# A change to a kernel

A Trainium2 kernel in Tile for eight cores. Each change is traced through the code before it is run; then its result is given, and at the end why.

## The inputs

The reference program's inputs, by name, type and shape, before any split over the cores:

~~~text
L0_attn_x: bfloat16 [8, 1024, 256]
L0_attn_W_kv_down: bfloat16 [256, 128]
L0_attn_W_k_up: bfloat16 [128, 256]
L0_attn_W_v_up: bfloat16 [128, 256]
L0_attn_W_q: bfloat16 [256, 256]
L0_attn_W_q_rope: bfloat16 [256, 32]
L0_attn_W_k_rope: bfloat16 [128, 32]
L0_attn_W_o: bfloat16 [256, 256]
L0_ffn_wqkv: bfloat16 [2, 256, 1536]
L0_ffn_q_scale: bfloat16 [2, 64]
L0_ffn_k_scale: bfloat16 [2, 64]
L0_ffn_wo: bfloat16 [2, 512, 256]
L0_ffn_ln_g: bfloat16 [2, 256]
L0_ffn_ln_b: bfloat16 [2, 256]
L0_ffn_w1: bfloat16 [2, 256, 1364]
L0_ffn_b1: bfloat16 [2, 1364]
L0_ffn_w2: bfloat16 [2, 682, 256]
L0_ffn_b2: bfloat16 [2, 256]
~~~

## The kernel

This version passes the check below.

~~~python
import math
from contextlib import ExitStack
import numpy as np
import ml_dtypes
from concourse import mybir
import concourse.bass as bass
from concourse.libnrt import logical_to_physical_core_id, get_dma_mask_from_physical, PhysicalAddress
BF = mybir.dt.bfloat16
F32 = mybir.dt.float32
I32 = mybir.dt.int32
A = mybir.ActivationFunctionType
O = mybir.AluOpType
AX = mybir.AxisListType
PSUM = bass.MemoryType.PSUM
NBLK, W, D = 8, 1024, 256
NC_ = 4
C = 256
HT = 114
HID = 682
LNS = 40
S1S = 1.0 / math.sqrt(48.0)
NEGBIG = -3.0e38
SAFE_BOUND = 60.0
LNSET = "natural_log_exp_and_others"
NOSYNC = mybir.DependencyInfo(mybir.DependencyClass.NoSync, mybir.DependencyReason.DATA)
def input_shard_spec():
    return {"L0_attn_x": (("core_a", "core_b", "hbm"), None, None)}
def _bf(a):
    return np.ascontiguousarray(a.astype(ml_dtypes.bfloat16))
CM_ID, CM_SH, CM_CA, CM_EB, CM_QE, CM_RE, CM_S4, CM_N = 0, 128, 256, 384, 512, 544, 576, 704
def _consts():
    t = np.arange(W, dtype=np.float64)
    inv = 1.0 / 10000.0 ** (np.arange(0, 32, 2) / 32.0)
    fr = np.outer(inv, t)
    c16, s16 = np.cos(fr), np.sin(fr)
    rope = np.stack([np.concatenate([c16] * 4, 0), np.concatenate([s16] * 4, 0)], 1)
    half = np.arange(0, 64, 2, dtype=np.float64)
    inv = 1.0 / 10000.0 ** (half / 64.0)
    fr = np.outer(inv, t)
    base = (half + 0.4 * 64) / (1.4 * 64)
    sc = base[:, None] ** ((t[None, :] - W // 2) / 64.0)
    c, s = np.cos(fr), np.sin(fr)
    xp = np.stack([c * sc, s * sc, c / sc, s / sc], 1)
    xp = np.concatenate([xp] * 4, 0)
    cm = np.zeros((128, CM_N), np.float64)
    cm[:, CM_ID:CM_ID + 128] = np.eye(128)
    cm[:, CM_SH:CM_SH + 128] = np.eye(128, k=1)
    cm[127, CM_CA] = 1.0
    for p in range(128):
        cm[p, CM_EB + 32 * (p // 32):CM_EB + 32 * (p // 32) + 32] = 1.0
    for t_ in range(2):
        for p in range(128):
            cm[p, CM_QE + 16 * t_ + 8 * t_ + p // 16] = 1.0
    cm[0:32, CM_RE:CM_RE + 16] = 1.0
    cm[32:64, CM_RE + 16:CM_RE + 32] = 1.0
    cm[0, CM_S4:CM_S4 + 128] = 1.0
    return _bf(rope), _bf(xp), _bf(cm)
class Act:
    def __init__(self, tc, sc):
        self.tc, self.sc = tc, sc
        self.reset()
    def reset(self):
        self.head, self.seg, self.pending = None, [], False
    def rec(self, r):
        ins = r.ins
        if self.pending and self.seg:
            for i in self.seg:
                self.tc.add_manual_dep(ins, i.name, NOSYNC, reason="act order")
            self.head, self.seg, self.pending = ins, [ins], False
        else:
            self.pending = False
            if self.head is not None:
                self.tc.add_manual_dep(ins, self.head.name, NOSYNC, reason="act order")
            self.seg.append(ins)
        return r
    def fence(self):
        self.pending = True
    def act(self, *a, **k):
        return self.rec(self.sc.activation(*a, **k))
    def copy(self, *a, **k):
        return self.sc.copy(*a, **k)
def kernel(tc, ins, outs):
    nc = tc.nc
    v, g, sc, pe, sy = nc.vector, nc.gpsimd, nc.scalar, nc.tensor, nc.sync
    act = Act(tc, sc)
    out = outs[0]
    pid = nc.partition_id()
    rope_np, xp_np, cm_np = _consts()
    rope_d = nc.inline_tensor(rope_np, name="rope_tab")
    xp_d = nc.inline_tensor(xp_np, name="xpos_tab")
    cm_d = nc.inline_tensor(cm_np, name="cmat")
    es = ExitStack()
    pool = lambda name, bufs, **k: es.enter_context(tc.tile_pool(name=name, bufs=bufs, **k))
    cst = pool("cst", 1)
    psS = pool("psS", 2, space=PSUM)
    psM = pool("psM", 4, space=PSUM)
    def mm(shape=(128, 512), dt=F32, nm="mm"):
        return psM.tile(list(shape), dt, name=nm, tag="mm")
    early = tc.tile_pool(name="early", bufs=1)
    ea = early.__enter__()
    X = cst.tile([128, NBLK, D], BF, name="X")
    xr = ins["L0_attn_x"][0].rearrange("(b p) d -> p b d", p=128)
    cm = cst.tile([128, CM_N], BF, name="cm")
    wkd = ea.tile([128, 2, 128], BF, name="wkd")
    wqr = ea.tile([128, 2, 64], BF, name="wqr")
    wkr = ea.tile([128, 64], BF, name="wkr")
    wq = ea.tile([128, 2, 256], BF, name="wq")
    wku = ea.tile([128, 256], BF, name="wku")
    rope = ea.tile([64, 2, W], BF, name="rope")
    wvu = ea.tile([128, 256], BF, name="wvu")
    qsr = ea.tile([1, 4, 64], BF, name="qsr")
    xp = cst.tile([128, 4, W], BF, name="xp")
    wo0 = cst.tile([128, 2, 256], BF, name="wo_s1")
    b1r = ea.tile([1, 2, 1364], BF, name="b1r")
    b2r = ea.tile([1, 2, 256], BF, name="b2r")
    lgb = ea.tile([4, 256], BF, name="lgb")
    wst, LW = [], [{}, {}]
    wkv_r = [ins["L0_ffn_wqkv"][l].rearrange("(k p) c -> p k c", p=128) for l in range(2)]
    sc.dma_start(out=cm[:], in_=cm_d[:, :])
    sy.dma_start(out=X[:, 0:4], in_=xr[:, 0:4])
    sy.dma_start(out=X[:, 4:8], in_=xr[:, 4:8])
    sc.dma_start(out=wkd[:], in_=ins["L0_attn_W_kv_down"].rearrange("(k p) c -> p k c", p=128))
    sy.dma_start(out=wqr[:, :, 0:32], in_=ins["L0_attn_W_q_rope"].rearrange("(k p) c -> p k c", p=128))
    sy.dma_start(out=wkr[:, 0:32], in_=ins["L0_attn_W_k_rope"][:, :])
    sy.dma_start(out=wku[:], in_=ins["L0_attn_W_k_up"][:, :])
    sy.dma_start(out=wq[:], in_=ins["L0_attn_W_q"].rearrange("(k p) c -> p k c", p=128))
    sy.dma_start(out=rope[:], in_=rope_d[:, :, :])
    sy.dma_start(out=qsr[:, 0:2].rearrange("p l d -> p (l d)"), in_=ins["L0_ffn_q_scale"].rearrange("l d -> (l d)").unsqueeze(0))
    sy.dma_start(out=qsr[:, 2:4].rearrange("p l d -> p (l d)"), in_=ins["L0_ffn_k_scale"].rearrange("l d -> (l d)").unsqueeze(0))
    sy.dma_start(out=xp[:], in_=xp_d[:, :, :])
    sy.dma_start(out=wvu[:], in_=ins["L0_attn_W_v_up"][:, :])
    for l in range(2):
        wst.append(ea.tile([128, 2, 1024], BF, name=f"wst{l}"))
        sy.dma_start(out=wst[l][:], in_=wkv_r[l][:, :, 0:1024])
    sy.dma_start(out=b1r[:].rearrange("p l c -> p (l c)"), in_=ins["L0_ffn_b1"].rearrange("l c -> (l c)").unsqueeze(0))
    sy.dma_start(out=b2r[:].rearrange("p l c -> p (l c)"), in_=ins["L0_ffn_b2"].rearrange("l c -> (l c)").unsqueeze(0))
    sy.dma_start(out=lgb[0:2], in_=ins["L0_ffn_ln_g"][:, :])
    sy.dma_start(out=lgb[2:4], in_=ins["L0_ffn_ln_b"][:, :])
    sy.dma_start(out=wo0[:], in_=ins["L0_attn_W_o"].rearrange("(k p) c -> p k c", p=128))
    for l in range(2):
        d = LW[l]
        d["wv"] = cst.tile([128, 2, 512], BF, name=f"wv{l}")
        sy.dma_start(out=d["wv"][:], in_=wkv_r[l][:, :, 1024:1536])
        d["wo"] = cst.tile([128, 4, 256], BF, name=f"wo{l}")
        sy.dma_start(out=d["wo"][:], in_=ins["L0_ffn_wo"][l].rearrange("(k p) c -> p k c", p=128))
        d["w1"] = cst.tile([128, 2, 1364], BF, name=f"w1{l}")
        sy.dma_start(out=d["w1"][:], in_=ins["L0_ffn_w1"][l].rearrange("(k p) c -> p k c", p=128))
        d["w2"] = cst.tile([HT, 6, 256], BF, name=f"w2{l}")
        sy.dma_start(out=d["w2"][:, 0:5], in_=ins["L0_ffn_w2"][l, 0:5 * HT].rearrange("(k p) c -> p k c", p=HT))
        sy.dma_start(out=d["w2"][0:HID - 5 * HT, 5], in_=ins["L0_ffn_w2"][l, 5 * HT:HID])
    ident = cm[:, CM_ID:CM_ID + 128]
    warm = psS.tile([128, 2, 512], F32, name="warm", tag="S")
    for i in range(14):
        pe.matmul(warm[:, i % 2], lhsT=ident, rhs=cm[:, 0:512], start=True, stop=True)
    act.rec(sc.preload_act_table_set(LNSET))
    epst = cst.tile([128, 3], F32, name="epst")
    g.memset(epst[:, 0:1], 1e-5)
    g.memset(epst[:, 1:2], 0.5 * LNS * math.log(2.0))
    g.memset(epst[:, 2:3], 1e-35)
    ones = cst.tile([1, 256], BF, name="ones")
    g.memset(ones[:], 1.0)
    wqp = cst.tile([128, 2, 4, 128], BF, name="wqp")
    wkp = cst.tile([128, 4, 2, 128], BF, name="wkp")
    g.memset(wqp[:], 0.0)
    g.memset(wkp[:], 0.0)
    va = cst.tile([128, NBLK, 16, 17], BF, name="va")
    g.memset(va[:, :, :, 16:17], 1.0)
    v.tensor_scalar_mul(wqr[:, :, 32:48], wqr[:, :, 16:32], -1.0)
    v.tensor_copy(wqr[:, :, 48:64], wqr[:, :, 0:16])
    v.tensor_scalar_mul(wkr[:, 32:48], wkr[:, 16:32], -1.0)
    v.tensor_copy(wkr[:, 48:64], wkr[:, 0:16])
    def ln_rstd(p, mv, nb, nm):
        r = p.tile([128, nb], F32, name=f"rs{nm}", tag=f"rs{nm}")
        act.act(r[:], mv, A.Ln, bias=epst[:, 0:1])
        act.act(r[:], r[:], A.Exp, scale=-0.5)
        return r
    qsx = ea.tile([1, 4, 2, 4, 32], BF, name="qsx")
    for a in range(4):
        g.tensor_copy(qsx[:, a], qsr[:, a].rearrange("p (h d) -> p h d", h=2).unsqueeze(2).to_broadcast((1, 2, 4, 32)))
    QS = []
    for l in range(2):
        p = mm((128, 4), F32, "prep")
        for qk in range(2):
            for hf in range(2):
                pe.matmul(p[:, 2 * qk + hf:2 * qk + hf + 1],
                          lhsT=qsx[:, 2 * qk + l, hf].rearrange("p r d -> p (r d)"),
                          rhs=ones[:, 0:1], start=True, stop=True)
        qs = cst.tile([128, 8], F32, name=f"qs{l}")
        v.tensor_copy(qs[:, 0:4], p[:])
        v.tensor_scalar_mul(qs[:, 4:8], p[:], -1.0)
        QS.append(qs)
    xT = cst.tile([128, 2, W], BF, name="xT")
    ckv = cst.tile([128, W], BF, name="ckv")
    rp = cst.tile([64, W], BF, name="rp")
    mx = ea.tile([32, 2], F32, name="mx")
    mxk = ea.tile([32, 2], F32, name="mxk")
    for hf4 in range(2):
        cs = slice(512 * hf4, 512 * hf4 + 512)
        st = ea.tile([128, 4, 6], F32, name="st", tag=f"st{hf4}")
        mv = ea.tile([128, 4, 2], F32, name="mv", tag=f"mv{hf4}")
        for b in range(4):
            v.bn_stats(st[:, b], X[:, 4 * hf4 + b])
            v.bn_aggr(mv[:, b], st[:, b])
        r = ln_rstd(ea, mv[:, :, 1], 4, f"a{hf4}")
        xn = ea.tile([128, 4, D], BF, name="xn", tag=f"xn{hf4}")
        p = mm((128, 2, 512), BF, "tp")
        for b in range(4):
            v.tensor_scalar(xn[:, b], X[:, 4 * hf4 + b], mv[:, b, 0:1], r[:, b:b + 1], O.subtract, O.mult)
            for k in range(2):
                pe.transpose(p[:, k, b * 128:(b + 1) * 128], xn[:, b, k * 128:(k + 1) * 128], ident)
        v.tensor_copy(xT[:, :, cs], p[:])
        p = mm()
        for k in range(2):
            pe.matmul(p[:], lhsT=wkd[:, k], rhs=xT[:, k, cs], start=k == 0, stop=k == 1)
        act.copy(ckv[:, cs], p[:])
        rr = psS.tile([128, 2, 512], F32, name="rr", tag="S")
        for hf in range(2):
            for k in range(2):
                pe.matmul(rr[0:32, hf], lhsT=wqr[:, k, 32 * hf:32 * hf + 32], rhs=xT[:, k, cs], start=k == 0, stop=k == 1)
            pe.matmul(rr[32:64, hf], lhsT=wkr[:, 32 * hf:32 * hf + 32], rhs=ckv[:, cs], start=True, stop=True)
        t12 = ea.tile([64, 2, 512], BF, name="t12", tag=f"t12{hf4}")
        v.tensor_mul(t12[:], rr[0:64], rope[:, :, cs])
        v.tensor_add(rp[:, cs], t12[:, 0], t12[:, 1])
        sq = ea.tile([128, 5, 512], BF, name="sq", tag=f"sq{hf4}")
        g.tensor_mul(sq[0:64, 4], rp[:, cs], rp[:, cs])
        for t in range(2):
            p = mm()
            pe.matmul(p[:], lhsT=wku[:, t * 128:(t + 1) * 128], rhs=ckv[:, cs], start=True, stop=True)
            act.act(sq[:, 2 + t], p[:], A.Square)
            p = mm()
            for k in range(2):
                pe.matmul(p[:], lhsT=wq[:, k, t * 128:(t + 1) * 128], rhs=xT[:, k, cs], start=k == 0, stop=k == 1)
            act.act(sq[:, t], p[:], A.Square)
        for i, m_ in ((0, mx), (1, mxk)):
            p = mm((32, 512), F32, "ssq")
            for t in range(2):
                pe.matmul(p[0:16], lhsT=cm[:, CM_QE + 16 * t:CM_QE + 16 * t + 16], rhs=sq[:, 2 * i + t], start=t == 0, stop=False)
            pe.matmul(p[0:16], lhsT=cm[0:64, CM_RE + 16 * i:CM_RE + 16 * i + 16], rhs=sq[0:64, 4], start=False, stop=True)
            v.tensor_reduce(m_[0:16, hf4:hf4 + 1], p[0:16], AX.X, O.max)
    mxb = ea.tile([16, 2], BF, name="mxb")
    v.tensor_tensor(mxb[:, 0:1], mx[0:16, 0:1], mx[0:16, 1:2], O.max)
    v.tensor_tensor(mxb[:, 1:2], mxk[0:16, 0:1], mxk[0:16, 1:2], O.max)
    p = mm((1, 2, 16), F32, "fl")
    for i in range(2):
        pe.matmul(p[:, i], lhsT=mxb[:, i:i + 1], rhs=ident[0:16, 0:16], start=True, stop=True)
    fr = ea.tile([1, 64], F32, name="fr")
    v.tensor_copy(fr[:, 0:32], p[:].rearrange("p a b -> p (a b)"))
    v.tensor_mul(fr[:, 32:48], fr[:, 0:16], fr[:, 16:32])
    v.tensor_reduce(fr[:, 48:49], fr[:, 32:48], AX.X, O.max)
    v.tensor_scalar_mul(fr[:, 48:49], fr[:, 48:49], (S1S / SAFE_BOUND) ** 2)
    qs2 = ea.tile([1, 4, 64], F32, name="qs2")
    g.tensor_mul(qs2[:], qsr[:], qsr[:])
    v.tensor_reduce(fr[:, 49:53], qs2[:], AX.X, O.max)
    v.tensor_mul(fr[:, 53:55], fr[:, 49:51], fr[:, 51:53])
    v.tensor_scalar_mul(fr[:, 53:55], fr[:, 53:55], (8.0 / SAFE_BOUND) ** 2)
    v.tensor_reduce(fr[:, 55:56], fr[:, 53:55], AX.X, O.max)
    v.tensor_tensor(fr[:, 56:57], fr[:, 55:56], fr[:, 48:49], O.max)
    flag = cst.tile([1, 1], I32, name="flag")
    v.tensor_scalar(flag[:], fr[:, 56:57], 1.0, None, O.is_gt)
    for b in range(0, NBLK, 2):
        p = mm((128, 2, 256))
        for i in range(2):
            pe.matmul(p[:, i], lhsT=ckv[:, (b + i) * 128:(b + i + 1) * 128], rhs=wvu[:], start=True, stop=True)
        v.tensor_copy(va[:, b:b + 2, :, 0:16], p[:].rearrange("p b (h d) -> p b h d", d=16))
    for e in range(2):
        for k in range(2):
            v.tensor_copy(wqp[:, k, :, 64 * e:64 * e + 32], wq[:, k].rearrange("p (t e d) -> p e t d", e=2, d=32)[:, e])
        for m in range(2):
            v.tensor_copy(wkp[:, :, m, 64 * e + 16 * m:64 * e + 16 * m + 16],
                          wku[:].rearrange("p (t e m d) -> p e m t d", e=2, m=2, d=16)[:, e, m])
    for l in range(2):
        d = LW[l]
        d["wp"] = cst.tile([128, 2, 2, 2, 2, 128], BF, name=f"wp{l}")
        for k in range(2):
            for qk in range(2):
                for gr in range(2):
                    c0 = qk * 512 + gr * 256
                    v.tensor_copy(d["wp"][:, k, qk, gr].rearrange("p a (h x) -> p a h x", x=32),
                                  wst[l][:, k, c0:c0 + 256].rearrange("p (h a x) -> p a h x", a=2, x=32))
        p = mm((128, 12), F32, "prep")
        b1 = cst.tile([128, 12], F32, name=f"b1{l}")
        for m in range(12):
            c0 = (m // 6) * HID + (m % 6) * HT
            sz = HT if m % 6 < 5 else HID - 5 * HT
            pe.matmul(p[0:sz, m:m + 1], lhsT=b1r[:, l, c0:c0 + sz], rhs=ones[:, 0:1], start=True, stop=True)
        for m0 in (0, 6):
            z = HID - 5 * HT
            v.tensor_copy(b1[0:HT, m0:m0 + 5], p[0:HT, m0:m0 + 5])
            v.tensor_copy(b1[0:z, m0 + 5:m0 + 6], p[0:z, m0 + 5:m0 + 6])
        d["b1"] = b1
    p = mm((128, 2, 4), BF, "prep")
    for k in range(2):
        pe.transpose(p[:, k], lgb[:, k * 128:(k + 1) * 128], ident[0:4, 0:4])
    gb = cst.tile([128, 2, 4], F32, name="gb")
    v.tensor_copy(gb[:], p[:])
    p = mm((128, 2, 256), F32, "prep")
    pe.matmul(p[:].rearrange("p a b -> p (a b)"), lhsT=ones[:, 0:128], rhs=b2r[:].rearrange("p l c -> p (l c)"), start=True, stop=True)
    b2b = cst.tile([128, 2, 256], BF, name="b2b")
    act.copy(b2b[:], p[:])
    early.__exit__(None, None, None)
    ka = cst.tile([128, 4, 2, W], BF, name="ka")
    Y = cst.tile([128, NBLK, D], BF, name="Y")
    X1 = X
    wk = pool("wk", 1, reuse_waits="tile")
    w2p = pool("w2p", 2, reuse_waits="tile")
    w3p = pool("w3p", 4, reuse_waits="tile")
    pp1 = pool("pp1", 10, reuse_waits="tile")
    pp2 = pool("pp2", 6, reuse_waits="tile")
    land = nc.dram_tensor("land", [2, 8, 128, 4 * D], BF)
    CH = [{}, {}]
    safe = [False]
    DONE = set()
    QA = {}
    QB = [cst.tile([128, 4, 2, C], BF, name=f"qb{i}") for i in range(2)]
    for i in range(2):
        g.memset(QB[i][0:64, :, 1], 0.0)
        g.memset(QB[i][64:128, :, 0], 0.0)
    def s1q(c):
        cs = slice(C * c, C * c + C)
        qa = QB[c % 2]
        QA[c] = qa
        for t0 in (0, 2):
            p = mm((128, 2, C), F32, "pq")
            for i in range(2):
                for k in range(2):
                    pe.matmul(p[:, i], lhsT=wqp[:, k, t0 + i], rhs=xT[:, k, cs], start=k == 0, stop=k == 1)
            act.copy(qa[0:64, t0:t0 + 2, 0], p[0:64])
            v.tensor_copy(qa[64:128, t0:t0 + 2, 1], p[64:128])
            yield
        for t0 in range(4):
            p = mm((128, 2, C), F32, "pk")
            for i in range(2):
                pe.matmul(p[:, i], lhsT=wkp[:, t0, i], rhs=ckv[:, cs], start=True, stop=True)
            if t0 % 2:
                act.copy(ka[:, t0, :, cs], p[:])
            else:
                v.tensor_copy(ka[:, t0, :, cs], p[:])
            yield
        for e in range(2):
            sy.dma_start(out=qa[64 * e + 32:64 * e + 64, :, e], in_=rp[0:32, cs].unsqueeze(1).to_broadcast((32, 4, C)))
            sy.dma_start(out=ka[64 * e + 32:64 * e + 64].rearrange("p t m n -> p (t m) n")[:, :, cs],
                         in_=rp[32:64, cs].unsqueeze(1).to_broadcast((32, 8, C)))
        yield
    def neg_rows(M):
        nm = w2p.tile([128, 2, 4], BF, name="nm", tag="nm")
        v.tensor_scalar_mul(nm[:], M[:], -1.0)
        NM = wk.tile([128, 4, C], BF, name="NM", tag="lnt")
        v.memset(NM[:], 0.0)
        for h in range(4):
            p = mm((1, 2, 128), BF, "nt")
            for qb in range(2):
                pe.transpose(p[:, qb], nm[:, qb, h:h + 1], ident)
            v.tensor_copy(NM[0:1, h], p[:].rearrange("p a b -> p (a b)"))
        return NM
    def s1_max(c, T):
        M = w2p.tile([128, 2, 4], F32, name="M1", tag="M1")
        for qb in range(2):
            n = (2 * c + qb + 1) * 128
            for e in range(2):
                for m in range(2):
                    s = psS.tile([128, 1024], F32, name="sm", tag="S")
                    for o0 in range(0, n, 512):
                        w_ = min(512, n - o0)
                        pe.matmul(s[:, o0:o0 + w_], lhsT=QA[c][64 * e:64 * e + 64, T, e, qb * 128:qb * 128 + 128],
                                  rhs=ka[64 * e:64 * e + 64, T, m, o0:o0 + w_], start=True, stop=True)
                    t_ = pp1.tile([128, 1024], BF, name="smt", tag="pt")
                    act.copy(t_[:, 0:n], s[:, 0:n])
                    g.affine_select(out=t_[:, n - 128:n], in_=t_[:, n - 128:n], pattern=[[-1, 128]], compare_op=O.is_ge,
                                    fill=NEGBIG, base=0, channel_multiplier=1)
                    v.tensor_reduce(M[:, qb, 2 * e + m:2 * e + m + 1], t_[:, 0:n], AX.X, O.max)
        return neg_rows(M)
    def loc_max(gr, qT, kT, prev):
        M = w2p.tile([128, 2, 4], F32, name="M1", tag="M1")
        for qb in range(2):
            js = [(kT, qb, 1)]
            if qb == 1:
                js.insert(0, (kT, 0, 0))
            elif prev:
                js.insert(0, (prev[0], 1, 0))
            n = 128 * len(js)
            for h in range(4):
                r0 = 32 * h
                s = psS.tile([128, 1024], F32, name="sm", tag="S")
                for i, (kt, kb, _) in enumerate(js):
                    for hf in range(2):
                        pe.matmul(s[:, 128 * i:128 * i + 128], lhsT=qT[r0:r0 + 32, gr, hf, qb * 128:qb * 128 + 128],
                                  rhs=kt[r0:r0 + 32, gr, hf, kb * 128:kb * 128 + 128], start=hf == 0, stop=hf == 1,
                                  tile_position=(r0, 0))
                t_ = pp1.tile([128, 1024], BF, name="smt", tag="pt")
                act.copy(t_[:, 0:n], s[:, 0:n])
                for i, (_, _, cur) in enumerate(js):
                    sg = -1 if cur else 1
                    ap = t_[:, 128 * i:128 * i + 128]
                    g.affine_select(out=ap, in_=ap, pattern=[[sg, 128]], compare_op=O.is_ge, fill=NEGBIG, base=0,
                                    channel_multiplier=-sg)
                v.tensor_reduce(M[:, qb, h:h + 1], t_[:, 0:n], AX.X, O.max)
        return neg_rows(M)
    s4 = cm[:, CM_S4:CM_S4 + 128]
    def s1(c):
        qa = QA[c]
        ob = wk.tile([128, 2, 256], BF, name="ob", tag="ob")
        def scores(T, m, NM):
            P = []
            for t in range(c, -1, -1):
                s = psS.tile([128, 2, 512], F32, name="s1", tag="S")
                pt = pp1.tile([128, 2, 512], BF, name="pt", tag="pt")
                for i in range(2):
                    kb = 2 * t + i
                    q0 = 128 if (t == c and i == 1) else 0
                    o_ = s[:, i].rearrange("p (e n) -> p e n", e=2)[:, :, q0:C]
                    pe.matmul(o_, lhsT=ka[:, T, m, kb * 128:(kb + 1) * 128], rhs=qa[:, T, :, q0:C], start=True, stop=NM is None)
                    if NM is not None:
                        for e in range(2):
                            pe.matmul(s[:, i, C * e + q0:C * e + C], lhsT=s4, rhs=NM[:, 2 * e + m, q0:C], start=False, stop=True)
                if t < c:
                    act.act(pt[:], s[:], A.Exp, scale=S1S)
                else:
                    act.act(pt[:, 0], s[:, 0], A.Exp, scale=S1S)
                    pv1 = pt[:, 1].rearrange("p (e n) -> p e n", e=2)[:, :, 128:C]
                    act.act(pv1, s[:, 1].rearrange("p (e n) -> p e n", e=2)[:, :, 128:C], A.Exp, scale=S1S)
                    for i in range(2):
                        ap = pt[:, i].rearrange("p (e n) -> p e n", e=2)[:, :, 128 * i:128 * i + 128]
                        g.affine_select(out=ap, in_=ap, pattern=[[0, 2], [1, 128]],
                                        compare_op=O.is_ge, fill=0.0, base=0, channel_multiplier=-1)
                P.insert(0, pt)
                yield
            return P
        def pv(T, m, P):
            o = mm((128, 2, 2, 17), F32, "o1")
            for qb in range(2):
                nk = 2 * c + qb + 1
                order = list(range(nk)) if c else list(range(nk - 1, -1, -1))
                for e in range(2):
                    for n_, kb in enumerate(order):
                        col = C * e + 128 * qb
                        pe.matmul(o[:, qb, e], lhsT=P[kb // 2][:, kb % 2, col:col + 128],
                                  rhs=va[:, kb, 4 * T + 2 * e + m], start=n_ == 0, stop=n_ == nk - 1)
            rc = w2p.tile([128, 2, 2], F32, name="rc", tag="rc")
            v.reciprocal(rc[:], o[:, :, :, 16])
            v.tensor_mul(ob[:, :, 64 * T:64 * T + 64].rearrange("p b (e m d) -> p b e m d", e=2, d=16)[:, :, :, m], o[:, :, :, 0:16],
                         rc[:].unsqueeze(3).to_broadcast((128, 2, 2, 16)))
        todo = None
        for T in range(4):
            NM = s1_max(c, T) if safe[0] else None
            for m in range(2):
                P = yield from scores(T, m, NM)
                if todo:
                    pv(*todo)
                todo = (T, m, P)
                yield
        pv(*todo)
        yield
        p = mm((128, 2, C), BF, "tp")
        for b in range(2):
            for k in range(2):
                pe.transpose(p[:, k, b * 128:(b + 1) * 128], ob[:, b, k * 128:(k + 1) * 128], ident)
        oT = wk.tile([128, 2, C], BF, name="oT1", tag="oT1")
        v.tensor_copy(oT[:], p[:])
        p = mm((128, 2, 256))
        for b in range(2):
            for k in range(2):
                pe.matmul(p[:, b], lhsT=oT[:, k, b * 128:(b + 1) * 128], rhs=wo0[:, k], start=k == 0, stop=k == 1)
        b0 = 2 * c
        v.tensor_add(X1[:, b0:b0 + 2], p[:], X[:, b0:b0 + 2])
        st = w2p.tile([128, 2, 6], F32, name="st1", tag="st1")
        mv = w2p.tile([128, 2, 2], F32, name="mv1", tag="mv1")
        for b in range(2):
            v.bn_stats(st[:, b], X1[:, b0 + b])
            v.bn_aggr(mv[:, b], st[:, b])
        r = ln_rstd(w2p, mv[:, :, 1], 2, "b")
        for b in range(2):
            v.tensor_scalar(Y[:, b0 + b], X1[:, b0 + b], mv[:, b, 0:1], r[:, b:b + 1], O.subtract, O.mult)
        DONE.add((0, c))
        yield
    def attn(l, c):
        while (l, c) not in DONE or (c > 0 and (l, c - 1, "kv") not in DONE):
            yield
        d = LW[l]
        cs = slice(C * c, C * c + C)
        b0 = 2 * c
        xs = w2p.tile([128, 2 * C + 1], BF, name="xs", tag=f"xs{l}")
        if c == 0:
            g.memset(xs[:, C:C + 1], 0.0)
        else:
            g.tensor_copy(xs[:, C:C + 1], CH[l]["xs"][:, 2 * C:2 * C + 1])
        CH[l]["xs"] = xs
        p = mm((128, 2, C), BF, "tp")
        for b in range(2):
            for k in range(2):
                pe.transpose(p[:, k, b * 128:(b + 1) * 128], Y[:, b0 + b, k * 128:(k + 1) * 128], ident)
        act.copy(xs[:, 0:C], p[:, 0])
        act.copy(xs[:, C + 1:2 * C + 1], p[:, 1])
        hT = [xs[:, 0:C], xs[:, C:2 * C]]
        raw = w2p.tile([128, 2, 2, 2, C], BF, name="raw", tag="raw")
        TB = []
        for qk in range(2):
            T = w3p.tile([128, 2, 2, C], BF, name="tb", tag="tb")
            q_ = QS[l]
            v.tensor_scalar_mul(T[:, :, 0], xp[:, 2 * qk:2 * qk + 2, cs], q_[:, 2 * qk:2 * qk + 1])
            v.tensor_scalar_mul(T[:, 0, 1], xp[:, 2 * qk, cs], q_[:, 2 * qk + 1:2 * qk + 2])
            v.tensor_scalar_mul(T[:, 1, 1], xp[:, 2 * qk + 1, cs], q_[:, 2 * qk + 5:2 * qk + 6])
            TB.append(T)
        rb = w2p.tile([128, 2, 2, C], BF, name="rb", tag="rb")
        sqs = []
        for qk in range(2):
            for gr in range(2):
                p = mm((128, 2, C), F32, "pr")
                for hf in range(2):
                    for k in range(2):
                        pe.matmul(p[:, hf], lhsT=d["wp"][:, k, qk, gr, hf], rhs=hT[k], start=k == 0, stop=k == 1)
                if gr == 0:
                    act.copy(raw[:, qk, gr], p[:])
                else:
                    v.tensor_copy(raw[:, qk, gr], p[:])
                sq = w3p.tile([128, 2, C], BF, name="sq", tag="sq")
                g.tensor_mul(sq[:], raw[:, qk, gr], raw[:, qk, gr])
                sqs.append(sq)
                yield "proj" if qk == 1 and gr == 0 else None
        for qk in range(2):
            ss = mm((128, 2, C), F32, "ss")
            for gr in (1, 0):
                for hf in range(2):
                    pe.matmul(ss[:, gr], lhsT=cm[:, CM_EB:CM_EB + 128], rhs=sqs[2 * qk + gr][:, hf], start=hf == 0, stop=hf == 1)
            lnt = wk.tile([128, 2, C], F32, name="lnt", tag="lnt")
            act.act(lnt[:], ss[:], A.Ln, scale=float(2.0 ** LNS), bias=epst[:, 2:3])
            act.act(rb[:, qk], lnt[:], A.Exp, scale=-0.5, bias=epst[:, 1:2])
            v.tensor_scalar_min(rb[:, qk], rb[:, qk], 1e12)
            yield
        vt = w2p.tile([128, 2, 8, 65], BF, name="vt", tag=f"vt{l}")
        g.memset(vt[:, :, :, 64:65], 1.0)
        for b in range(2):
            p = mm()
            for k in range(2):
                pe.matmul(p[:], lhsT=hT[k][:, b * 128:(b + 1) * 128], rhs=d["wv"][:, k], start=k == 0, stop=k == 1)
            act.copy(vt[:, b, :, 0:64], p[:].rearrange("p (h d) -> p h d", d=64))
        yield
        qT = w2p.tile([128, 2, 2, C], BF, name="qT", tag="qT")
        kT = w2p.tile([128, 2, 2, C], BF, name="kT", tag=f"kT{l}")
        for qk, dst in ((0, qT), (1, kT)):
            rw = raw[:, qk]
            v.tensor_mul(rw, rw, rb[:, qk].unsqueeze(2).to_broadcast((128, 2, 2, C)))
            aa = wk.tile([128, 2, 2, C], BF, name="aa", tag="aa")
            T = TB[qk]
            v.tensor_mul(aa[:], rw, T[:, 0].unsqueeze(1).to_broadcast((128, 2, 2, C)))
            v.tensor_mul(rw, rw, T[:, 1].unsqueeze(1).to_broadcast((128, 2, 2, C)))
            for hf in range(2):
                v.tensor_add(dst[:, :, hf], aa[:, :, hf], rw[:, :, 1 - hf])
            yield
        assert c == 0 or (l, c - 1, "kv") in DONE
        prev = CH[l].get("prev")
        CH[l]["prev"] = (kT, vt)
        DONE.add((l, c, "kv"))
        on = wk.tile([128, 2, 512], BF, name="on", tag=f"on{l}")
        PT = []
        for gr in range(2):
            pts = []
            PT.append(pts)
            S = [psS.tile([128, 2, 512], F32, name="s2", tag="S") for _ in range(2)]
            jobs = [(kT, 0, 128, 0, 256), (kT, 128, 384, 128, 128)]
            if prev:
                jobs.insert(0, (prev[0], 128, 0, 0, 128))
            NM = loc_max(gr, qT, kT, prev) if safe[0] else None
            for kt, k0, o0, q0, n in jobs:
                for hf in range(2):
                    for pe_ in range(4):
                        r0 = 32 * pe_
                        lm = pe.matmul(S[pe_ // 2][:, pe_ % 2, o0:o0 + n], lhsT=kt[r0:r0 + 32, gr, hf, k0:k0 + 128],
                                  rhs=qT[r0:r0 + 32, gr, hf, q0:q0 + n], start=hf == 0, stop=hf == 1 and NM is None,
                                  tile_position=(r0, 0))
                if NM is not None:
                    for h in range(4):
                        lm = pe.matmul(S[h // 2][:, h % 2, o0:o0 + n], lhsT=s4, rhs=NM[:, h, q0:q0 + n], start=False, stop=True)
            for pr in range(2):
                s = S[pr]
                pt = pp2.tile([128, 2, 512], BF, name="pt2", tag="pt2")
                z = 0 if prev else 128
                act.act(pt[:, :, z:512], s[:, :, z:512], A.Exp, scale=8.0)
                pv = pt[:].rearrange("p e (i s n) -> p e i s n", s=2, n=128)
                ap = pv[:, :, :, 1]
                g.affine_select(out=ap, in_=ap, pattern=[[0, 2], [0, 2], [1, 128]], compare_op=O.is_ge, fill=0.0,
                                base=0, channel_multiplier=-1)
                if prev:
                    ap = pv[:, :, :, 0]
                    g.affine_select(out=ap, in_=ap, pattern=[[0, 2], [0, 2], [-1, 128]], compare_op=O.is_ge, fill=0.0,
                                    base=0, channel_multiplier=1)
                else:
                    ap = pv[:, :, 1, 0]
                    g.affine_select(out=ap, in_=ap, pattern=[[0, 2], [-1, 128]], compare_op=O.is_ge, fill=0.0,
                                    base=0, channel_multiplier=1)
                pts.append(pt)
            yield
        for gr in range(2):
            pts = PT[gr]
            for qb in range(2):
                o = mm((128, 4, 65), F32, "o2")
                for h in range(4):
                    pt = pts[h // 2][:, h % 2]
                    js = [(256 * qb + 128, vt[:, qb])]
                    if qb == 1:
                        js.insert(0, (256, vt[:, 0]))
                    elif prev:
                        js.insert(0, (0, prev[1][:, 1]))
                    for n_, (o0, vv) in enumerate(js):
                        om = pe.matmul(o[:, h], lhsT=pt[:, o0:o0 + 128], rhs=vv[:, 4 * gr + h], start=n_ == 0, stop=n_ == len(js) - 1)
                        if gr == 0 and qb == 0 and h == 0 and n_ == 0:
                            tc.add_manual_dep(om.ins, lm.ins.name, NOSYNC, reason="pe order")
                rc = w2p.tile([128, 4], F32, name="rc2", tag="rc2")
                v.reciprocal(rc[:], o[:, :, 64])
                v.tensor_mul(on[:, qb, 256 * gr:256 * gr + 256].rearrange("p (h d) -> p h d", d=64), o[:, :, 0:64],
                             rc[:].unsqueeze(2).to_broadcast((128, 4, 64)))
            yield
        oT = wk.tile([128, 4, C], BF, name="oT2", tag="oT2")
        p = mm((128, 4, C), BF, "tp")
        for b in range(2):
            for k in range(4):
                pe.transpose(p[:, k, b * 128:(b + 1) * 128], on[:, b, k * 128:(k + 1) * 128], ident)
        v.tensor_copy(oT[:], p[:])
        p = mm((128, 2, 256))
        for b in range(2):
            for k in range(4):
                pe.matmul(p[:, b], lhsT=oT[:, k, b * 128:(b + 1) * 128], rhs=d["wo"][:, k], start=k == 0, stop=k == 3)
        v.tensor_add(Y[:, b0:b0 + 2], p[:], Y[:, b0:b0 + 2])
        yield
        sh = mm((128, 2, 128), F32, "sh")
        for b in range(2):
            if b == 1:
                pb = Y[:, b0, 128:256]
            else:
                pb = CH[l].get("last")
            pe.matmul(sh[:, b], lhsT=cm[:, CM_SH:CM_SH + 128], rhs=Y[:, b0 + b, 128:256], start=True, stop=pb is None)
            if pb is not None:
                pe.matmul(sh[:, b], lhsT=cm[:, CM_CA:CM_CA + 128], rhs=pb, start=False, stop=True)
        if c < NC_ - 1:
            last = w2p.tile([128, 128], BF, name="last", tag=f"last{l}")
            g.tensor_copy(last[:], Y[:, b0 + 1, 128:256])
            CH[l]["last"] = last[:]
        st = w2p.tile([128, 2, 2, 6], F32, name="stf", tag="stf")
        mv = w2p.tile([128, 2, 2], F32, name="mvf", tag="mvf")
        for b in range(2):
            v.bn_stats(st[:, b, 0], Y[:, b0 + b, 0:128])
            v.bn_stats(st[:, b, 1], sh[:, b])
            v.bn_aggr(mv[:, b], st[:, b].rearrange("p a s -> p (a s)"))
        r = ln_rstd(w2p, mv[:, :, 1], 2, "f")
        xn = w2p.tile([128, 2, D], BF, name="xn2", tag="xn2")
        for b in range(2):
            v.tensor_scalar(xn[:, b, 0:128], Y[:, b0 + b, 0:128], mv[:, b, 0:1], r[:, b:b + 1], O.subtract, O.mult)
            v.tensor_scalar(xn[:, b, 128:256], sh[:, b], mv[:, b, 0:1], r[:, b:b + 1], O.subtract, O.mult)
        hT2 = w2p.tile([128, 2, C], BF, name="hT2", tag=f"hT2{l}")
        p = mm((128, 2, C), BF, "tp")
        for b in range(2):
            for k in range(2):
                pe.transpose(p[:, k, b * 128:(b + 1) * 128], xn[:, b, k * 128:(k + 1) * 128], ident)
        for k in range(2):
            v.tensor_scalar(hT2[:, k], p[:, k], gb[:, k, l:l + 1], gb[:, k, 2 + l:3 + l], O.mult, O.add)
        CH[l]["hT", c] = hT2
        res = w2p.tile([128, 2, 256], BF, name="res", tag=f"res{l}")
        g.tensor_add(res[:], Y[:, b0:b0 + 2], b2b[:, l].unsqueeze(1).to_broadcast((128, 2, 256)))
        if l == 1:
            g.tensor_add(res[:], res[:], X1[:, b0:b0 + 2])
        CH[l]["res", c] = res[:]
        yield
    def ffn1(l, c):
        d = LW[l]
        hT2 = CH[l]["hT", c]
        u = w2p.tile([128, 6, C], BF, name="u", tag=f"u")
        for m in range(6):
            sz = HT if m < 5 else HID - 5 * HT
            p = mm((128, 2, C), F32, "pf")
            for ag in (1, 0):
                c0 = ag * HID + m * HT
                for k in range(2):
                    pe.matmul(p[0:sz, ag], lhsT=d["w1"][:, k, c0:c0 + sz], rhs=hT2[:, k], start=k == 0, stop=k == 1)
            gl = w2p.tile([128, C], BF, name="gl", tag="gl")
            act.act(gl[0:sz], p[0:sz, 1], A.Gelu, bias=d["b1"][0:sz, 6 + m:7 + m])
            v.scalar_tensor_tensor(u[0:sz, m], p[0:sz, 0], d["b1"][0:sz, m:m + 1], gl[0:sz], O.add, O.mult)
            yield
        CH[l]["u", c] = u
    def ffn2(l, c):
        d = LW[l]
        b0 = 2 * c
        u = CH[l]["u", c]
        p = mm((128, 2, 256))
        for b in range(2):
            for m in range(6):
                sz = HT if m < 5 else HID - 5 * HT
                pe.matmul(p[:, b], lhsT=u[0:sz, m, b * 128:(b + 1) * 128], rhs=d["w2"][0:sz, m], start=m == 0, stop=m == 5)
        v.tensor_add((Y if l == 0 else X1)[:, b0:b0 + 2], p[:], CH[l]["res", c])
        DONE.add((l + 1, c))
        yield
    def run(*gens):
        gens = [x for x in gens if x is not None]
        while gens:
            for x in list(gens):
                if next(x, "end") == "end":
                    gens.remove(x)
    def w(gen, k=1):
        while True:
            for _ in range(k):
                if next(gen, "end") == "end":
                    return
            yield
    def par(*gens):
        gens = list(gens)
        while gens:
            for x in list(gens):
                if next(x, "end") == "end":
                    gens.remove(x)
            yield
    def chain(*gens):
        for x in gens:
            yield from x
    def gelus(*gens):
        act.fence()
        run(*gens)
        act.fence()
        act.rec(sc.preload_act_table_set(LNSET))
    def until(gen, mark):
        while True:
            x = next(gen, "end")
            if x in (mark, "end"):
                return
            yield
    def take(gen, n):
        for _ in range(n):
            if next(gen, "end") == "end":
                return
            yield
    def send(cc, ci):
        for arm in tc.SwitchCoreId([mybir.EngineType.Pool]):
            r = arm.logical % 8
            me = logical_to_physical_core_id(arm.logical, arm.node_id_4)
            if r == 0:
                if ci == 0:
                    cc.wait_entry_barrier(synchronizes=[land[:, :, :, :]])
            else:
                dst = logical_to_physical_core_id(arm.logical - r, arm.node_id_4)
                pa = PhysicalAddress.from_phys(dst, node_id=arm.node_id_4)
                cc.remote_dma(land[ci, r], X1[:, 4 * ci:4 * ci + 4].rearrange("p b d -> p (b d)"), remote_sem=cc.sems[ci],
                              pid=pa.pnc, routing_id=pa.rid, dma_engine_mask=get_dma_mask_from_physical(me, dst))
    def recv(cc):
        for arm in tc.SwitchCoreId([mybir.EngineType.Pool]):
            r = arm.logical % 8
            me = logical_to_physical_core_id(arm.logical, arm.node_id_4)
            if r == 0:
                for ci in range(2):
                    tot = sum(bin(get_dma_mask_from_physical(logical_to_physical_core_id(arm.logical + q, arm.node_id_4), me)).count("1")
                              for q in range(1, 8))
                    cc.wait_inc(cc.sems[ci], tot, acquire=[land[ci]])
    with es:
        cc = es.enter_context(tc.collective(replica_groups=[list(range(8))], shared_outs=[land[:, :, :, :]], sems=2))
        unsafe = nc.values_load(flag[0:1, 0:1], min_val=0, max_val=1)
        with tc.If(unsafe > 0) as cond:
            act.reset()
            act.rec(sc.preload_act_table_set(LNSET))
            safe[0] = True
            for c in range(NC_):
                run(s1q(c))
                run(s1(c))
            for l in range(2):
                for c in range(NC_):
                    run(attn(l, c))
                    gelus(ffn1(l, c))
                    run(ffn2(l, c))
            send(cc, 0)
            send(cc, 1)
        with cond.Else():
            act.reset()
            act.rec(sc.preload_act_table_set(LNSET))
            safe[0] = False
            CH[0].clear()
            DONE.clear()
            CH[1].clear()
            run(s1q(0))
            run(s1(0), s1q(1))
            def group(gen):
                act.fence()
                run(gen)
                act.fence()
                act.rec(sc.preload_act_table_set(LNSET))
            run(w(s1(1), 2), attn(0, 0), s1q(2))
            run(attn(0, 1), w(s1(2), 2), s1q(3))
            p02, p10 = attn(0, 2), attn(1, 0)
            def g1():
                yield from par(ffn1(0, 0), until(p02, "proj"))
                yield from ffn2(0, 0)
                yield from par(ffn1(0, 1))
                yield from ffn2(0, 1)
            group(g1())
            run(w(s1(3), 2), chain(p10, attn(1, 1)), chain(p02, attn(0, 3)))
            p12 = attn(1, 2)
            def g2():
                yield from par(ffn1(0, 2))
                yield from ffn2(0, 2)
                yield from par(ffn1(0, 3))
                yield from ffn2(0, 3)
                yield from par(ffn1(1, 0))
                yield from ffn2(1, 0)
                yield from par(ffn1(1, 1), until(p12, "proj"))
                yield from ffn2(1, 1)
            group(g2())
            send(cc, 0)
            run(p12, attn(1, 3))
            def g3():
                yield from ffn1(1, 2)
                yield from ffn2(1, 2)
                yield from ffn1(1, 3)
                yield from ffn2(1, 3)
            group(g3())
            send(cc, 1)
        act.reset()
        recv(cc)
        with tc.If(pid == 0):
            for ci in range(2):
                for r in range(8):
                    src = X1[:, 4 * ci:4 * ci + 4] if r == 0 else land[ci, r].rearrange("p (b d) -> p b d", d=D)
                    (sy if r % 2 else sc).dma_start(out=out[r, ci * 512:ci * 512 + 512].rearrange("(b p) d -> p b d", p=128), in_=src)
~~~

## The check

Each version is built for the chip and then run in the instruction-level simulator with its race detector on. The run must end, and the outputs must be finite and agree with the reference within bounds. A version can fail by a data race, a semaphore race, a deadlock, NaN or inf, wrong values, a read of memory that it has not written, or a refusal by the build. The simulator fills memory that was never written with NaN and refuses most reads of bytes that still belong to an earlier tile. Tile gives a tile its slot at its first write; tiles of one tag take their slots in the order in which the code first writes them, while other ready work may be reordered; a deadlock over slots is found when the kernel is built.

## Change 1, to the kernel above

~~~diff
--- before.py
+++ after.py
@@ -303,9 +303,10 @@
     X1 = X
     wk = pool("wk", 1, reuse_waits="tile")
     w2p = pool("w2p", 2, reuse_waits="tile")
+    r3p = pool("r3p", 3, reuse_waits="tile")
     w3p = pool("w3p", 4, reuse_waits="tile")
-    pp1 = pool("pp1", 10, reuse_waits="tile")
-    pp2 = pool("pp2", 6, reuse_waits="tile")
+    pp1 = pool("pp1", 9, reuse_waits="tile")
+    pp2 = pool("pp2", 5, reuse_waits="tile")
     land = nc.dram_tensor("land", [2, 8, 128, 4 * D], BF)
     CH = [{}, {}]
     safe = [False]
@@ -317,6 +318,8 @@
         g.memset(QB[i][64:128, :, 0], 0.0)
     def s1q(c):
         cs = slice(C * c, C * c + C)
+        while c > 1 and ("s1", c - 2) not in DONE:
+            yield
         qa = QB[c % 2]
         QA[c] = qa
         for t0 in (0, 2):
@@ -340,6 +343,7 @@
             sy.dma_start(out=qa[64 * e + 32:64 * e + 64, :, e], in_=rp[0:32, cs].unsqueeze(1).to_broadcast((32, 4, C)))
             sy.dma_start(out=ka[64 * e + 32:64 * e + 64].rearrange("p t m n -> p (t m) n")[:, :, cs],
                          in_=rp[32:64, cs].unsqueeze(1).to_broadcast((32, 8, C)))
+        DONE.add(("q", c))
         yield
     def neg_rows(M):
         nm = w2p.tile([128, 2, 4], BF, name="nm", tag="nm")
@@ -397,6 +401,8 @@
         return neg_rows(M)
     s4 = cm[:, CM_S4:CM_S4 + 128]
     def s1(c):
+        while ("q", c) not in DONE:
+            yield
         qa = QA[c]
         ob = wk.tile([128, 2, 256], BF, name="ob", tag="ob")
         def scores(T, m, NM):
@@ -471,9 +477,10 @@
         for b in range(2):
             v.tensor_scalar(Y[:, b0 + b], X1[:, b0 + b], mv[:, b, 0:1], r[:, b:b + 1], O.subtract, O.mult)
         DONE.add((0, c))
+        DONE.add(("s1", c))
         yield
     def attn(l, c):
-        while (l, c) not in DONE or (c > 0 and (l, c - 1, "kv") not in DONE):
+        while (l, c) not in DONE or (c > 0 and (l, c - 1, "xs") not in DONE):
             yield
         d = LW[l]
         cs = slice(C * c, C * c + C)
@@ -484,6 +491,7 @@
         else:
             g.tensor_copy(xs[:, C:C + 1], CH[l]["xs"][:, 2 * C:2 * C + 1])
         CH[l]["xs"] = xs
+        DONE.add((l, c, "xs"))
         p = mm((128, 2, C), BF, "tp")
         for b in range(2):
             for k in range(2):
@@ -491,10 +499,10 @@
         act.copy(xs[:, 0:C], p[:, 0])
         act.copy(xs[:, C + 1:2 * C + 1], p[:, 1])
         hT = [xs[:, 0:C], xs[:, C:2 * C]]
-        raw = w2p.tile([128, 2, 2, 2, C], BF, name="raw", tag="raw")
+        raw = r3p.tile([128, 2, 2, 2, C], BF, name="raw", tag="raw")
         TB = []
         for qk in range(2):
-            T = w3p.tile([128, 2, 2, C], BF, name="tb", tag="tb")
+            T = r3p.tile([128, 2, 2, C], BF, name="tb", tag="tb")
             q_ = QS[l]
             v.tensor_scalar_mul(T[:, :, 0], xp[:, 2 * qk:2 * qk + 2, cs], q_[:, 2 * qk:2 * qk + 1])
             v.tensor_scalar_mul(T[:, 0, 1], xp[:, 2 * qk, cs], q_[:, 2 * qk + 1:2 * qk + 2])
@@ -546,11 +554,12 @@
             for hf in range(2):
                 v.tensor_add(dst[:, :, hf], aa[:, :, hf], rw[:, :, 1 - hf])
             yield
-        assert c == 0 or (l, c - 1, "kv") in DONE
+        while c > 0 and (l, c - 1, "kv") not in DONE:
+            yield
         prev = CH[l].get("prev")
         CH[l]["prev"] = (kT, vt)
         DONE.add((l, c, "kv"))
-        on = wk.tile([128, 2, 512], BF, name="on", tag=f"on{l}")
+        on = w2p.tile([128, 2, 512], BF, name="on", tag=f"on{l}")
         PT = []
         for gr in range(2):
             pts = []
@@ -621,6 +630,8 @@
                 pe.matmul(p[:, b], lhsT=oT[:, k, b * 128:(b + 1) * 128], rhs=d["wo"][:, k], start=k == 0, stop=k == 3)
         v.tensor_add(Y[:, b0:b0 + 2], p[:], Y[:, b0:b0 + 2])
         yield
+        while c > 0 and (l, c - 1, "last") not in DONE:
+            yield
         sh = mm((128, 2, 128), F32, "sh")
         for b in range(2):
             if b == 1:
@@ -634,6 +645,7 @@
             last = w2p.tile([128, 128], BF, name="last", tag=f"last{l}")
             g.tensor_copy(last[:], Y[:, b0 + 1, 128:256])
             CH[l]["last"] = last[:]
+            DONE.add((l, c, "last"))
         st = w2p.tile([128, 2, 2, 6], F32, name="stf", tag="stf")
         mv = w2p.tile([128, 2, 2], F32, name="mvf", tag="mvf")
         for b in range(2):
@@ -777,8 +789,7 @@
                 run(gen)
                 act.fence()
                 act.rec(sc.preload_act_table_set(LNSET))
-            run(w(s1(1), 2), attn(0, 0), s1q(2))
-            run(attn(0, 1), w(s1(2), 2), s1q(3))
+            run(w(chain(s1(1), s1(2)), 2), attn(0, 0), attn(0, 1), chain(s1q(2), s1q(3)))
             p02, p10 = attn(0, 2), attn(1, 0)
             def g1():
                 yield from par(ffn1(0, 0), until(p02, "proj"))
@@ -786,7 +797,7 @@
                 yield from par(ffn1(0, 1))
                 yield from ffn2(0, 1)
             group(g1())
-            run(w(s1(3), 2), chain(p10, attn(1, 1)), chain(p02, attn(0, 3)))
+            run(w(s1(3), 2), p10, p02, attn(1, 1), attn(0, 3))
             p12 = attn(1, 2)
             def g2():
                 yield from par(ffn1(0, 2))
~~~

### Trace

1. The diff, hunk by hunk.
 - Pools: new `r3p` (3 buffers); `pp1` 10 to 9; `pp2` 6 to 5.
 - `s1q`: waits for `("s1", c - 2)` and adds `("q", c)`.
 - `s1`: waits for `("q", c)` and adds `("s1", c)`.
 - `attn` start: waits on the predecessor's `"xs"` instead of `"kv"`.
 - `raw` moves to `r3p` (2 to 3 slots), and so does `tb` (4 to 3).
 - The `"kv"` assert becomes a yielding wait; `on{l}` goes from 1 to 2 slots; a `"last"` wait and flag appear.
 - Schedule: the two first runs merge; the third runs `p10, p02, attn(1,1), attn(0,3)` side by side.

2. Space, since a pool was added. `raw` is 4096 B, +4096. `tb` is 2048 B, -2048. `on0` and `on1` are 2048 B each, +4096. `pt` and `pt2` are 2048 B each, -4096. Net +2048 B. The total:
 - `cst`: X 4096, cm 1408, xp 8192, wo0 1024, layer weights 25280, wqp and wkp 4096, va 4352, xT 4096, ckv and rp 4096, wp 8192, ka 16384, Y 4096, QB 8192, b2b 1024, small tiles about 800: 95328.
 - `wk`: lnt 2048, ob 1024, oT1 1024, aa 2048, oT2 2048: 8192.
 - `w2p`: 28192 per buffer, twice: 56384.
 - `r3p` 18432, `w3p` 4096, `pp1` 18432, `pp2` 10240.
 
 The sum is 211104 B. The Trainium skill's SBUF page gives about 208 KiB usable, 212992 B. It fits with about 1,700 B over, and with either shrink undone it would not. Tight, but inside.

3. Can a generator wait for ever? Unsafe arm: `run(s1q(c))` then `run(s1(c))`. For c=2, `("s1",0)` is set; each `("q",c)` precedes its `s1`. Each `attn(l,c)` follows the whole of `attn(l,c-1)`, so `"xs"`, `"kv"` and `"last"` exist. The else arm calls `DONE.clear()`.
 Else arm: `s1q(0)` sets `("q",0)`; `s1q(1)` has c=1 and does not wait. In the merged run `s1q(2)` finds `("s1",0)`; `s1q(3)` yields until `s1(1)` ends, near round 13 (about 26 steps at two per round); `s1(2)` needs `("q",2)`, set long before. `attn(0,1)` starts when `(0,1)` appears. Every wait is met.

4. Is QB overwritten too early in emission? `s1q(3)` writes `QB[1]`, which `s1(1)` reads. Its writes are issued only after `DONE.add(("s1", c))` for c=1, hence after all reads by `s1(1)`. `s1(3)` runs later, with `("q",3)` set. The dependency tracker sees the right order.

5. Does `attn(1,1)` read a complete `xs` of `p10`? `"xs"` is added before `act.copy(xs[:, C + 1:2 * C + 1], p[:, 1])`, so the flag precedes the write of column 2C. No `yield` lies between the flag and the copies; the first is in the projection loop. When `attn(1,1)` takes its turn the write has been issued, and its carry copy is ordered behind it.

6. Does `prev` keep its order? In the third run `p10` and `attn(1,1)` take the same steps per round, `p10` first. Projection fills rounds 1-4, `ss` 5-6, `vt` 7, rotation 8-9. In round 10 `p10` sets `CH[1]["prev"]` and `(1,0,"kv")`, then `attn(1,1)` passes its loop and reads that pair. `kT1` and `vt1` have two slots each. `"last"` works alike: `p10` sets it before its next yield, and `attn(1,1)` reads it after. `attn(0,3)` starts near round 21, when `s1(3)` ends, with `p02` finished.

7. `tb`: three slots, two per attention, three attentions. Can they deadlock? Write order is p02 T0,T1, p10 T0,T1, (1,1) T0,T1. `p02` is three yields ahead (stopped at `"proj"`), so it rotates in rounds 5-6. p10 T1 waits for p02 T0, freed by p02's first rotation; (1,1) T0 for p02 T1; (1,1) T1 for p10 T0, freed by p10's first rotation.
 `aa`, one slot, goes p02, p02, p10 q, (1,1) q, p10 k, (1,1) k. p10 k needs (1,1) q finished, which needs (1,1) T0 and not T1. No edge turns back. `raw` has exactly three slots for three holders.

8. `rb` has two slots, and (1,1)'s is first written in round 5, while p02's last read is its round-6 rotation. That stalls `lnt`, and with it p10's second `ss` in the `mm` banks. Does p02's rotation need any of those? It needs its `rb` (written rounds 2-3), `raw`, `tb`, `aa`, and `qT`/`kT0` slots left by chunks 0 and 1. It uses no PSUM. It proceeds, so the stall ends. `Act.rec` ties activations only to the segment head, so ready ones may pass.
 `qT`: (1,1)'s slot comes from p02's score matmuls in rounds 7-8, fed by `S` banks and free `pt2` slots. Any `s1(3)` scores ahead of them need `pt` slots from earlier `pv` calls, whose `mm` banks drain once p02's rotation has run.

9. `sq` has four slots for interleaved holders. p02's fourth waits for p02's first `ss`, which reads only `sqs[0]` and `sqs[1]`. Then p10 0, (1,1) 0, p10 1, (1,1) 1 fill the slots; p10's third waits for p10's first `ss`. That lies behind `pr` tiles in the `mm` order, and those are released by copies to `raw`, not by `sq`. It clears.

10. `pt2` with five slots. Order: p10 g0 (2), (1,1) g0 (2), p10 g1 (2), (1,1) g1 (2). p10 g1's second tile waits for p10's first PV group. That group has a manual edge behind p10's last score matmul `lm`, whose two `S` banks come from (1,1) g0's exps, already placed in slots. The matmuls issue, PV frees two slots, and the exp follows. An `s1(3)` `pv` ahead of it in `mm` order reads tiles scored about three rounds earlier. For (1,1) g1 the same chain holds with its own `lm`. `on1` has two slots, so p10 and (1,1) do not contend.

11. `pp1` with nine: `s1(3)` holds four old and four new tiles before `pv(*todo)`, eight in all. The safe arm's `smt` tile is read off before its scores, so nine suffice.

12. Group boundaries: before g1 the `hT2`/`res` holders are (0,0),(0,1); before g2 two per layer; before g3 (1,2),(1,3). Two slots per layer tag cover each. `p02` up to `"proj"` issues only copies on ScalarE, so no Exp or Ln falls among the Gelus. `p12` with `attn(1,3)`: three yields apart, so `tb` resolves as in step 7.

13. Weighing: no fault was found. No new operand form or engine appears. The riskiest places are the three-slot `tb` and five-slot `pt2`; p02's lead from `until(p02, "proj")` closes the first, and at the second the per-attention `lm` edge with order p10 then (1,1) makes no cycle. The remaining risk is the margin of about 1,700 B or a slot cycle not traced. The forecast is a pass.

Verdict before the run: it passes the check (chance of passing: 80 in 100).

### Result

The version passed the check.

## Why change 1 passed

A near version deadlocked:

~~~text
concourse.bass_interp.DeadlockException: Deadlock detected!
Tile vt_13431 (needed by I-13432, InstMemset from kernel.py::538) is waiting for a slot of tag 'vt1' of pool 'w2p' (bufs=2); all of that tag's slots are held by vt_11376, vt_11421.
Tile tb_12765 (needed by I-12766, InstTensorScalarPtr from kernel.py::507) is waiting for a slot of tag 'tb' (without tag= or offset=, a tile's tag is its name) of pool 'r3p' (bufs=3); all of that tag's slots are held by tb_12301, tb_12305, tb_12761.
Tile on_11659 (needed by I-11862, InstTensorTensor from kernel.py::618) is waiting for a slot of tag 'on1' of pool 'wk' (bufs=1); all of that tag's slots are held by on_11608.
[cut]
~~~

From that version to this one:

~~~diff
--- before.py
+++ after.py
@@ -306,6 +306,6 @@
     r3p = pool("r3p", 3, reuse_waits="tile")
     w3p = pool("w3p", 4, reuse_waits="tile")
-    pp1 = pool("pp1", 10, reuse_waits="tile")
-    pp2 = pool("pp2", 6, reuse_waits="tile")
+    pp1 = pool("pp1", 9, reuse_waits="tile")
+    pp2 = pool("pp2", 5, reuse_waits="tile")
     land = nc.dram_tensor("land", [2, 8, 128, 4 * D], BF)
     CH = [{}, {}]
@@ -560,5 +560,5 @@
         CH[l]["prev"] = (kT, vt)
         DONE.add((l, c, "kv"))
-        on = wk.tile([128, 2, 512], BF, name="on", tag=f"on{l}")
+        on = w2p.tile([128, 2, 512], BF, name="on", tag=f"on{l}")
         PT = []
         for gr in range(2):
~~~

The place most easily broken is `on` in the hunk that makes it `w2p.tile([128, 2, 512], BF, name="on", tag=f"on{l}")`. The run that begins `run(w(s1(3), 2), p10, p02` now emits `p10` and `attn(1, 1)` in step, both using `on1`. Per round the code order is PV group 0 of `p10`, group 0 of `attn(1, 1)`, then group 1 of each. `p10` frees its `on1` only after the transposes that follow its group 1.

With one slot, the group 0 multiplies of `attn(1, 1)` must wait for that release. Before each multiply, `v.reciprocal(rc[:], o[:, :, 64])` writes an `rc2` tile; two of them take both `rc2` slots of `w2p`. Group 1 of `p10` then likely finds no `rc2`, so `on1` is never released. The near message names `on_11659`, needed by I-11862, an InstTensorTensor, waiting while `on_11608` holds the only slot. Its `rc2` side is not printed, so that link is likely; the `vt1` and `tb` waits are likely consequences.

Two `on` slots let those multiplies run and free `rc2`. The rule, first writes in code order, comes from the check's description. The pool shrinks pay for it: 10 and 6 buffers would total 215200 B against about 208 KiB. The original kernel had one slot, protected by `chain(p10, attn(1,1))`.

On a chip. No chip run of this version is shown, and a pass in the simulator leaves that open.

The trace in hindsight. The forecast was right. Step 10 decided it with "`on1` has two slots, so p10 and (1,1) do not contend", but it never followed `rc2`, and step 13 ranked `tb` and `pt2` as riskiest instead.

Step 9 is false in "Then p10 0": `p10` runs before `p02` in round 1, so its first `sq` precedes the fourth of `p02`.

Step 10 is false in "whose two `S` banks come from (1,1) g0's exps": `w(s1(3), 2)` runs first each round, and its steps 21 and 22 put two score tiles between. Neither changes the outcome.

Step 2 recounts to 211104 B, margin about 1,700. The result settles the doubts left in step 13 about space and slot cycles.

To carry over. When two attentions that were chained are emitted in step, check each tile held across several of their yields for a slot per attention, and follow short-lived tags such as `rc2` whose release needs that tile.
